# A change to a kernel

A Trainium2 kernel in raw Bass. Each change is traced through the code before it is run; then its result is given, and at the end why.

## The inputs

The reference program's inputs, by name, type and shape:

~~~text
x: float32 [8, 512, 288]
cond_1152: float32 [8, 288]
L0_cond_P: float32 [288, 64]
L0_cond_W: float32 [2016, 288]
L0_cond_b: float32 [2016]
L1_cond_w_adaln: float32 [288, 1728]
L1_cond_b_adaln: float32 [1728]
L1_cond_w_qkv: float32 [288, 864]
L1_cond_b_qkv: float32 [864]
L1_cond_w_proj: float32 [288, 288]
L1_cond_b_proj: float32 [288]
L1_cond_w_gate: float32 [288, 4]
L1_cond_w1: float32 [4, 288, 1152]
L1_cond_b1: float32 [4, 1152]
L1_cond_w2: float32 [4, 1152, 288]
L1_cond_b2: float32 [4, 288]
~~~

## The kernel

This version passes the check below. Parts that the changes do not touch are left out, as marked.

~~~python
from contextlib import ExitStack
import concourse.bass as bass
from concourse import mybir
F32 = mybir.dt.float32
F32R = mybir.dt.float32r
BF16 = mybir.dt.bfloat16
I32 = mybir.dt.int32
ALU = mybir.AluOpType
ACT = mybir.ActivationFunctionType
AX = mybir.AxisListType
NB, T, C = 8, 512, 288
NT = T // 128
D = 64
CH = 96
NCH = C // CH
NH = 16
HD = C // NH
HP = 7
MT = 5
QK_TILE = (0, 2, 3, 1, 4)
MROWS = [HP * HD] * 4 + [2 * C - 4 * HP * HD]
NPAIR = 6
KROWS = NPAIR * HD
NPART = 3
SCALE = HD ** -0.5
NE = 4
HID = 1152
HT = HID // 128
STACK = 96
XW = 256 + STACK
VW = 20
STRIP = 32
# ... lines 33 to 36 left out
WREC = 3 * 128 + 2 * 128 + 2 * C
# ... lines 38 to 48 left out
GATE_OF = (2, 5, 3, 4)
# ... lines 50 to 53 left out
def build(nc, x, condT, P, WT, bU, w_adaln, b_adaln, w_qkv, b_qkv, w_proj, b_proj, w_gate, w1, b1T, w2, b2, out):
# ... lines 55 to 58 left out
    qk_d = nc.dram_tensor("qk_scratch", (2 * NH, NPART, HD, T), BF16).ap()
    xs_d = nc.dram_tensor("slot_scratch", (NE * REG, PW), F32).ap()
    wt_d = nc.dram_tensor("split_scratch", (NE * 128, HT * WREC), F32).ap()
    with ExitStack() as ctx:
        def sb(name, shape, dt=F32, c=ctx):
            return c.enter_context(nc.sbuf_tensor(name, shape, dt))
        def sem(name):
            return ctx.enter_context(nc.semaphore(name))
        R = [ctx.enter_context(nc.psum_tensor(f"ringR{k}", [128, 512], F32)) for k in range(2)]
        ST = [ctx.enter_context(nc.psum_tensor(f"ringS{k}", [128, 2, 512], F32)) for k in range(2)]
        OB = [ctx.enter_context(nc.psum_tensor(f"bankO{k}", [128, 512], F32)) for k in range(2)]
        bank = [R[0][:], R[1][:], ST[0][:, 0], ST[0][:, 1], ST[1][:, 0], ST[1][:, 1], OB[0][:], OB[1][:]]
        ident = sb("ident", [128, 128])
# ... lines 72 to 93 left out
        wp = sb("wp", [CH, NCH, C], F32, ab)
# ... lines 95 to 98 left out
        bp = sb("bp", [128, C], F32, ab)
        xT = sb("xT", [CH, NCH, T], F32, ab)
        zT = sb("zT", [D, T], F32, ab)
        wqh = sb("wqh", [128, 3, 3 * C], F32R, ab)
        wql = sb("wql", [128, 2, 3 * C], F32R, ab)
        bqk = sb("bqk", [128, MT], F32, ab)
        bv = sb("bv", [128, C], F32, ab)
        U = sb("U", [CH, NCH, D], F32, ab)
        xin = sb("xin", [128, NT, C], F32, ab)
# ... lines 108 to 152 left out
        X2 = sb("X2", [128, NB, NT, C], F32, ab)
# ... lines 154 to 156 left out
        Va = sb("Va", [128, NT, NH, STRIP], F32, ab)
# ... lines 158 to 162 left out
        xh = sb("xh", [128, NT, XW], F32, ab)
        F = sb("F", [128, 3, T], F32, ab)
        prt = sb("prt", [128, 2, NPART, T], BF16, ab)
        Hh = sb("Hh", [128, 3, T], F32R, ab)
        Hl = sb("Hl", [128, 2, T], F32R, ab)
# ... lines 168 to 171 left out
        idf = sb("idf", [128, NT, NE], F32, ab)
        idx = sb("idx", [128, NT, NE], I32, ab)
        QF = sb("QF", [128, 2, T], F32, ab)
# ... lines 175 to 177 left out
        mTs = sb("mTs", [48, 2, 128], BF16, ab)
# ... lines 179 to 181 left out
        rot = sb("rot", [D, C], F32, ab)
        modf = sb("modf", [128, 12], F32, ab)
        modn = sb("modn", [128, 12], F32, ab)
        yt = sb("yt", [128, 2, C], F32, ab)
        lg = sb("lg", [128, NT, NE], F32, ab)
# ... lines 187 to 225 left out
 w_free w_hi w_lo m1_ps gelu ghi glo m2_ps eb_in eg sadd csel xt_ps xt_hi xt_lo apart""".split()
        S = {n: sem(n) for n in names}
# ... lines 228 to 231 left out
        parts_out = [sem(f"parts_out{k}") for k in range(2)]
# ... lines 233 to 238 left out
        def fixed(i, n):
            return isinstance(i, int) and i == n
        def parts_stored(i, m):
            return (i * (3 - m % 2) + (m // 2 + 1)) * NPART * 16
        tok = OB[1][:, 0:NT * 2 * VW].rearrange("p (t s d) -> p t s d", t=NT, s=2)
        def m1_bank(t):
            return (ST[0][:, 0, :], ST[0][:, 1, :], ST[1][:, 0, :])[t % 3]
        def m2_bank(t):
            return (R[0][:], R[1][:], OB[0][:], OB[1][:])[t]
        def behind(i, h, n, first):
# ... lines 249 to 263 stand in the diff
            engine.wait_ge(sem, value)
# ... lines 265 to 475 left out
        def _(pool):
# ... lines 477 to 582 left out
                    pool.tensor_copy(Hh[0:rows, c, :], F[0:rows, c, :]).then_inc(S["hHi"], 1)
# ... lines 584 to 587 left out
            def last_parts(i, tiles=range(MT)):
                for m in tiles:
                    pool.wait_ge(S["qkm"], i * MT + m + 1)
                    rows = MROWS[QK_TILE[m]]
                    pool.tensor_tensor(prt[0:rows, m % 2, 2, :], QF[0:rows, m % 2, :], prt[0:rows, m % 2, 1, :], ALU.subtract).then_inc(S["qkl"], 1)
# ... lines 593 to 601 left out
            def scatter(i):
# ... lines 603 to 607 left out
                for t in range(NT):
                    for e in range(NE):
                        pool.indirect_dma_start(out=xs_d, out_offset=bass.IndirectOffsetOnAxis(ap=idx[:, t, e:e + 1], axis=0),
                                                in_=pay[:, t, :], in_offset=None, bounds_check=NE * REG - 1)\
                            .then_inc(S["scat"], 16)
            def sequence(i, first=False, second=False, last=False):
# ... lines 614 to 627 stand in the diff
                    scatter(i - 2)
# ... lines 629 to 657 left out
        def _(act):
# ... lines 659 to 696 left out
            for j in range(D):
# ... lines 698 to 700 left out
                if j + 1 < D:
                    act.wait_ge(S["upd"], 3 * j + 1)
                    act.activation(a0m[:, (j + 1) % 2:(j + 1) % 2 + 1], A[:, 0, j + 1:j + 2], ACT.Identity,
                                   scale=maskge[:, j + 1:j + 2]).then_inc(S["a0"], 1)
# ... lines 705 to 707 left out
            act.activation(XX[:, 1, :], bank[3][0:D, 0:D], ACT.Copy).then_inc(S["XT_ready"], 1)
            for k in range(5):
                act.wait_ge(S["p_X"], k + 1)
                act.activation(XX[:], bank[4][0:D, 0:2 * D].rearrange("p (k j) -> p k j", k=2), ACT.Copy)\
                    .then_inc(S["XT_ready"], 1)
# ... lines 713 to 757 stand in the diff
                    act.wait_ge(S["av_ps"], i * 32 + (2 * (h - 2) + k + 1))
                act.activation(PT[:, h % 2, 2 * k:2 * k + 2, :], ST[k][:], ACT.Exp, scale=SCALE)\
                    .then_inc(S["expd"], 1)
            def av_out(i, h):
                p, half = h // 2, h % 2
                act.wait_ge(S["av_ps"], i * 32 + (2 * h + 2))
# ... lines 764 to 827 stand in the diff
                    exps(NB - 1, h, 1)
# ... lines 829 to 838 stand in the diff
            act.wait_ge(yout, NB * 16)
            def rows_hi(s, u, c):
                rows = 128 if c < 2 else STACK
# ... lines 842 to 866 left out
        def _(v):
# ... lines 868 to 969 left out
            v.tensor_scalar(U[:, 1:NCH, :], pu[:, 1:NCH, :], -1.0, None, ALU.mult).then_inc(S["U_ready"], 1)
            v.scalar_tensor_tensor(U[:, 0, :], pu[:, 0, :], -1.0, ident[0:CH, 0:D], ALU.mult, ALU.add).then_inc(S["U_ready"], 1)
            v.tensor_scalar(UT[:, D:C], bank[7][0:D, D:C], -1.0, None, ALU.mult).then_inc(S["U_ready"], 1)
            v.scalar_tensor_tensor(UT[:, 0:D], bank[7][0:D, 0:D], -1.0, ident[0:D, 0:D], ALU.mult, ALU.add)\
# ... lines 974 to 984 stand in the diff
            def xrot_mean(i):
# ... lines 986 to 1008 left out
                v.tensor_tensor(Hl[:, c, :], F[:, c, :], Hh[:, c, :].bitcast(F32), ALU.subtract).then_inc(S["hLo"], 1)
            def qk_parts(i, tiles=range(MT)):
                for m in tiles:
                    rows, s = MROWS[QK_TILE[m]], m % 2
                    v.wait_ge(S["qkF"], i * MT + m + 1)
                    v.wait_ge(S["qkh"], i * MT + m + 1)
                    v.tensor_tensor(QF[0:rows, s, :], QF[0:rows, s, :], prt[0:rows, s, 0, :], ALU.subtract)\
# ... lines 1016 to 1027 stand in the diff
                v.tensor_reduce(mx[:, q, s, t:t + 1], R[t % 2][:], AX.X, ALU.max, negate=True).then_inc(S["smax"], 1)
            def max_parts(i, q):
                v.wait_ge(S["smax"], i * 64 + 16 * (q + 1))
# ... lines 1031 to 1043 left out
            def o_out(i, p):
                v.wait_ge(S["tok_ps"], i * 8 + p + 1)
                src = tok
                v.reciprocal(rec[:, p % 2], src[:, :, :, HD]).then_inc(S["orec"], 1)
                v.wait_ge(S["orec"], i * 8 + p + 1)
                if p == 0:
                    v.wait_ge(S["oT_ps"], i * 3)
# ... lines 1051 to 1062 stand in the diff
                    v.tensor_tensor(yt[:, n, :], yt[:, n, :], gat[:], ALU.mult).then_inc(S["yg"], 1)
            def x2_sum(i, pair):
                for n in range(2):
                    t = 2 * pair + n
                    v.wait_ge(S["yg"], i * 8 + (4 * pair + n + 3))
                    v.tensor_tensor(X2[:, i, t, :], X2[:, i, t, :], yt[:, n, :], ALU.add).then_inc(S["x2_1"], 1)
            def x2_stats(i, pair):
                for t in (2 * pair, 2 * pair + 1):
                    wait_apart(v, S["x2_1"], i * NT + t + 1)
                    v.bn_stats(st6[:, 1, t, :], X2[:, i, t, :]).then_inc(S["bst2"], 1)
# ... lines 1073 to 1076 left out
            def norm_tail(i, t):
                if t == 0:
                    v.wait_ge(S["nT_ps"], i * 3)
                    fronts = i + 3 if not isinstance(i, int) else min(i + 3, NB)
# ... lines 1081 to 1083 left out
            def seq(base, per, done=0):
                n = [done]
                def step(ins):
                    n[0] += 1
                    ins.then_inc(S["lgc"], 1)
                    v.wait_ge(S["lgc"], base * per + n[0])
                return step, n
            NLG = 12
# ... lines 1092 to 1098 stand in the diff
                step(v.tensor_tensor(ties[:], src[:], bc(m12[:, kth, :].unsqueeze(2), [128, NT, NE]), ALU.is_equal))
                step(v.tensor_tensor(ties[:], ties[:], rank[:], ALU.mult))
            def first_of(i, at, ties, mask):
                step, n = seq(i, NLG, at)
# ... lines 1103 to 1127 left out
            def places(i):
                v.tensor_tensor(idf[:], msk[:], back[:, i], ALU.mult).then_inc(S["masked"], 1)
                v.wait_ge(S["masked"], i * 8 + 7)
                v.tensor_tensor(idf[:], base[:, i], idf[:], ALU.subtract).then_inc(S["masked"], 1)
                v.wait_ge(S["masked"], i * 8 + 8)
# ... lines 1133 to 1139 stand in the diff
                v.wait_ge(S["g_exp"], i + 1)
                v.tensor_scalar(m12[:, 0, :], m12[:, 3, :], 1.0, None, ALU.add).then_inc(w, 1)
# ... lines 1142 to 1154 left out
            def weights(i, part):
# ... lines 1156 to 1158 left out
                    masks(i)
                if part == 2:
# ... lines 1161 to 1216 stand in the diff
                for t in range(NT):
                    norm_front(i, t)
# ... lines 1219 to 1227 left out
            for h in range(8, NH + 3):
                if h == 8:
                    for t in range(NT):
# ... lines 1231 to 1247 stand in the diff
            x2_mean(NB - 1)
            for t in range(NT):
# ... lines 1250 to 1318 left out
        def _(pe):
# ... lines 1320 to 1440 left out
            mm(bank[7][0:D, 0:C], Y[:], VT[:], start=True, stop=True).then_inc(S["p_U"], 1)
            pe.wait_ge(S["U_ready"], 4)
            pe.wait_ge(S["rotm"], 1)
# ... lines 1444 to 1462 stand in the diff
                for c in range(2):
                    for p, q in ((lh, rh), (ll, rh), (lh, rl)):
# ... lines 1465 to 1510 stand in the diff
                if h % 4 == 0 and k == 0:
                    pe.wait_ge(m_in[h // 4 % 2], (i * 2 + (h // 8 + 1)) * 16)
                if h or not fixed(i, 0):
# ... lines 1514 to 1519 left out
            def m_av(i, halves):
                for h, k in halves:
                    if h == 0 and k == 0:
                        pe.wait_ge(S["v_sb"], i * NT + NT)
                    if k == 0 and (h >= 2 or not fixed(i, 0)):
                        pe.wait_ge(S["avT"], i * NH + (h - 1))
                    pe.wait_ge(S["expd"], i * 32 + (2 * h + k + 1))
                for n in range(2):
                    for h, k in halves:
                        kt, at = 2 * k + n, 64 * (h % 2) + STRIP * n
                        last = mm(OB[0][at:at + STRIP, :], Va[:, kt, h, :], PT[:, h % 2, kt, :], start=(k == 0), stop=(k == 1))
                        if n == 1:
                            last.then_inc(S["av_ps"], 1)
# ... lines 1533 to 1566 stand in the diff
                        last = mm(r[:, t * NE:(t + 1) * NE], F[0:rows, c, t * 128:(t + 1) * 128], wg[0:rows, c, :],
                                  start=(c == 0), stop=(c == 2))
# ... lines 1569 to 1635 stand in the diff
                    m_tok(NB - 1, (h - 3) // 2)
                if h < NH:
                    m_shifted(NB - 1, h, 0)
                if h - 2 < NH:
                    m_av_step(NB - 1, h - 2)
                if h < NH:
# ... lines 1642 to 1656 stand in the diff
            mm(ring(0, S["table"], 1)[:, 0:NE], ones[:], acc[:, NT, :], start=True, stop=True).then_inc(S["cnt_ps"], 1)
            pe.wait_ge(S["table"], 1)
            def rows_in(s, u, c):
# ... lines 1660 to 1663 left out
                width = 128 if c < 2 else STACK
# ... lines 1665 to 1728 left out
~~~

## The check

Each version is built for the chip and then run in the instruction-level simulator with its race detector on. The run must end, and the outputs must be finite and agree with the reference within bounds. A version can fail by a data race, a semaphore race, a deadlock, NaN or inf, wrong values, a read of memory that it has not written, or a refusal by the build. The simulator fills memory that was never written with NaN and refuses most reads of bytes that still belong to an earlier tile.

## Change 1, to the kernel above

~~~diff
--- before.py
+++ after.py
@@ -249,15 +249,28 @@
             return (i, h - n) if h >= n else None if first else (i - 1, h - n + NH)
         def quad_before(i, h):
             return (i, h // 4 - 1) if h else (i - 1, 3)
-        XT_AT, Z_AT, DELTA_AT, NORM_AT, HT_AT, HLO_AT = 1, 3, 5, 7, 8, 10
-        QK_AT = {11: (0, 1), 12: (2,), 13: (3, 4)}
-        V_AT = 9
-        OT_AT, NORM2_AT = 11, 15
-        PROJ_AT = {12: (0, 1), 14: (2, 3)}
-        NT_AT, GATE_AT, TOP_AT, ROUTE_AT = 2, 4, 5, 8
-        QK_STEP = {(12, 0): 0, (12, 1): 1, (13, 0): 2, (14, 0): 3, (14, 1): 4}
+        A_, B_, C_, D_ = range(4)
+        XT_AT = {(0, C_): 0, (1, A_): 1, (1, B_): 2}
+        NT_AT = {(1, C_): 0, (2, B_): 1, (2, C_): 2}
+        Z_AT, GATE_AT, ROUTE_AT = (3, A_), (3, C_), (10, C_)
+        DELTA_AT = {(4, C_): 0, (5, A_): 1, (5, B_): 2, (5, C_): 3}
+        HT_AT = {(8, C_): 0, (8, D_): 1, (9, A_): 2}
+        V_AT = {(9, B_): 0, (9, C_): 1, (9, D_): 2, (10, A_): 3}
+        OT_AT = {(10, D_): 0, (11, B_): 1, (12, D_): 2}
+        QK_AT = {(11, A_): 0, (11, C_): 1, (12, C_): 2, (13, A_): 3, (13, C_): 4}
+        PROJ_AT = {(13, B_): 0, (13, D_): 1, (14, C_): 2, (14, D_): 3}
+        TOK_AT = {(h, B_ if h == 10 else A_) for h in range(0, NH, 2)}
+        MT_AT = {(h, B_) for h in range(0, NH, 4)}
+        STATS_AT, NORM_AT, TOP_AT, SHARE_AT, HLO_AT = 6, 7, 5, 8, 10
+        QK_STEP = {(11, 2): 0, (12, 0): 1, (13, 0): 2, (13, 2): 3, (14, 0): 4}
+        QK_LAST = {11: (0,), 12: (1,), 13: (2, 3), 14: (4,)}
+        MODULATE_AT, SPLIT_AT, NORM2_AT = 2, 8, 15
         UNIT_AT = {3: 0, 5: 1, 8: 2, 9: 3}
         XT_STEP = (5, 6, 7)
+        def side_bank(k, alone):
+            return R[k % 2] if alone else OB[1]
+        def ends(i):
+            return fixed(i, NB - 1) or fixed(i, NB - 2)
         def unit_no(i, e):
             return len(LATE) * NE + i * NE + e
         def wait_apart(engine, sem, value):
@@ -614,14 +627,14 @@
                 for h in range(NH):
                     if h in UNIT_AT and not last:
                         split_unit(unit_no(i, UNIT_AT[h]), UNIT_AT[h])
-                    if h == NT_AT and not (first or second):
+                    if h == MODULATE_AT and not (first or second):
                         modulate(i - 2)
-                    if h == DELTA_AT + 1 and not last:
+                    if h == STATS_AT and not last:
                         eps_pow(i + 1, 0, S["mvf"], S["rstd_f"], S["var_eps"])
-                    if h == HT_AT and not last:
+                    if h == SPLIT_AT and not last:
                         split_front(i + 1)
-                    if h in QK_AT and not last:
-                        last_parts(i + 1, QK_AT[h])
+                    if h in QK_LAST and not last:
+                        last_parts(i + 1, QK_LAST[h])
                     if h == NORM2_AT and not first:
                         eps_pow(i - 1, 1, S["mvn"], S["rstd_n"], S["var_eps2"])
                 if not (first or second):
@@ -713,45 +726,43 @@
             for b in range(NB):
                 act.wait_ge(S["p_rot"], b + 1)
                 act.activation(Gs[:, b, :], bank[b][0:D, 0:C], ACT.Copy).then_inc(S["rot_ready"], 1)
-            def xT_out(i):
-                for c in range(NCH):
-                    act.wait_ge(S["xT_ps"], i * 3 + c + 1)
-                    act.activation(xT[:, c, :], R[c % 2][0:CH, :], ACT.Copy).then_inc(S["xT_sb"], 1)
+            def xT_out(i, c):
+                act.wait_ge(S["xT_ps"], i * 3 + c + 1)
+                act.activation(xT[:, c, :], side_bank(c, fixed(i, 0))[0:CH, :], ACT.Copy).then_inc(S["xT_sb"], 1)
             def z_out(i):
                 act.wait_ge(S["z_ps"], i + 1)
-                act.activation(zT[:], R[1][0:D, :], ACT.Copy).then_inc(S["z_sb"], 1)
-            def hT_out(i, nosplit=False):
-                act.wait_ge(S["ld_modf"], i * 16 + 16)
-                for c in range(3):
-                    rows = 128 if c < 2 else STACK
-                    act.wait_ge(S["hT_ps"], i * 3 + c + 1)
-                    if c == 0 and not fixed(i, 0):
-                        act.wait_ge(S["hHi"], i * 4)
-                        act.wait_ge(S["hLo"], i * 2)
-                        if not fixed(i, 1):
-                            act.wait_ge(S["gl_ps"], i - 2)
-                    act.activation(F[0:rows, c, :], R[c % 2][0:rows, :], ACT.Identity, scale=modf[0:rows, 3 + c:4 + c],
-                                   bias=modf[0:rows, c:c + 1]).then_inc(S["hF"], 1)
-            def qk_out(i, tiles=range(MT)):
-                for m in tiles:
-                    g = QK_TILE[m]
-                    rows = MROWS[g]
-                    act.wait_ge(S["qk_ps"], i * MT + m + 1)
-                    if m >= 2:
-                        act.wait_ge(S["qkl"], i * MT + (m - 1))
-                        act.wait_ge(parts_out[m % 2], parts_stored(i, m - 2))
-                    elif not fixed(i, 0):
-                        act.wait_ge(S["qkl"], i * MT)
-                        act.wait_ge(parts_out[m % 2], parts_stored(i - 1, 4 - m % 2))
-                    src = R[(m + 1) % 2][0:rows, :]
-                    act.activation(QF[0:rows, m % 2, :], src, ACT.Identity, bias=bqk[0:rows, g:g + 1]).then_inc(S["qkF"], 1)
-                    act.activation(prt[0:rows, m % 2, 0, :], src, ACT.Identity, bias=bqk[0:rows, g:g + 1])\
-                        .then_inc(S["qkh"], 1)
+                act.activation(zT[:], side_bank(1, fixed(i, 0))[0:D, :], ACT.Copy).then_inc(S["z_sb"], 1)
+            def hT_out(i, c):
+                rows = 128 if c < 2 else STACK
+                if c == 0:
+                    act.wait_ge(S["ld_modf"], i * 16 + 16)
+                act.wait_ge(S["hT_ps"], i * 3 + c + 1)
+                if c == 0 and not fixed(i, 0):
+                    act.wait_ge(S["hHi"], i * 4)
+                    act.wait_ge(S["hLo"], i * 2)
+                    if not fixed(i, 1):
+                        act.wait_ge(S["gl_ps"], i - 2)
+                act.activation(F[0:rows, c, :], side_bank(c, fixed(i, 0))[0:rows, :], ACT.Identity, scale=modf[0:rows, 3 + c:4 + c],
+                               bias=modf[0:rows, c:c + 1]).then_inc(S["hF"], 1)
+            def qk_out(i, m):
+                g = QK_TILE[m]
+                rows = MROWS[g]
+                act.wait_ge(S["qk_ps"], i * MT + m + 1)
+                if m >= 2:
+                    act.wait_ge(S["qkl"], i * MT + (m - 1))
+                    act.wait_ge(parts_out[m % 2], parts_stored(i, m - 2))
+                elif not fixed(i, 0):
+                    act.wait_ge(S["qkl"], i * MT)
+                    act.wait_ge(parts_out[m % 2], parts_stored(i - 1, 4 - m % 2))
+                src = side_bank(m + 1, fixed(i, 0))[0:rows, :]
+                act.activation(QF[0:rows, m % 2, :], src, ACT.Identity, bias=bqk[0:rows, g:g + 1]).then_inc(S["qkF"], 1)
+                act.activation(prt[0:rows, m % 2, 0, :], src, ACT.Identity, bias=bqk[0:rows, g:g + 1])\
+                    .then_inc(S["qkh"], 1)
             def mT_out(i, q):
                 act.wait_ge(S["mT_ps"], i * 4 + q + 1)
                 if q >= 2 or not fixed(i, 0):
                     act.wait_ge(m_in[q % 2], (i * 2 + q // 2) * 16)
-                act.activation(mTs[:, q % 2, :], R[0][0:48, 0:64].bitcast(BF16), ACT.Copy).then_inc(S["mT_sb"], 1)
+                act.activation(mTs[:, q % 2, :], OB[1][0:48, 0:64].bitcast(BF16), ACT.Copy).then_inc(S["mT_sb"], 1)
             def exps(i, h, k):
                 act.wait_ge(S["st_ps"], i * 32 + (2 * h + k + 1))
                 if h >= 2 or not fixed(i, 0):
@@ -764,64 +775,73 @@
                 if half == 0 and (p or not fixed(i, 0)):
                     act.wait_ge(S["tok_ps"], i * 8 + p)
                 act.activation(oTh[64 * half:64 * half + 64, :], OB[0][64 * half:64 * half + 64, :], ACT.Copy).then_inc(S["avT"], 1)
-            def oT_out(i):
-                for c in range(NCH):
-                    act.wait_ge(S["oT_ps"], i * 3 + c + 1)
-                    act.activation(xT[:, c, :], R[c % 2][0:CH, :], ACT.Copy).then_inc(S["oT_sb"], 1)
-            def nT_out(i):
-                act.wait_ge(S["ld_modn"], i * 16 + 16)
-                for c in range(3):
-                    rows = 128 if c < 2 else STACK
-                    act.wait_ge(S["nT_ps"], i * 3 + c + 1)
-                    if c == 0:
-                        act.wait_ge(S["gl_ps"], i)
-                        fronts = i + 3 if not isinstance(i, int) else min(i + 3, NB)
-                        act.wait_ge(S["hHi"], fronts * 4)
-                        act.wait_ge(S["hLo"], fronts * 2)
-                    act.activation(F[0:rows, c, :], R[c % 2][0:rows, :], ACT.Identity,
-                                   scale=modn[0:rows, 9 + c:10 + c], bias=modn[0:rows, 6 + c:7 + c]).then_inc(S["nF"], 1)
+            def oT_out(i, c):
+                act.wait_ge(S["oT_ps"], i * 3 + c + 1)
+                act.activation(xT[:, c, :], side_bank(c, fixed(i, NB - 1))[0:CH, :], ACT.Copy).then_inc(S["oT_sb"], 1)
+            def nT_out(i, c):
+                rows = 128 if c < 2 else STACK
+                if c == 0:
+                    act.wait_ge(S["ld_modn"], i * 16 + 16)
+                act.wait_ge(S["nT_ps"], i * 3 + c + 1)
+                if c == 0:
+                    act.wait_ge(S["gl_ps"], i)
+                    fronts = i + 3 if not isinstance(i, int) else min(i + 3, NB)
+                    act.wait_ge(S["hHi"], fronts * 4)
+                    act.wait_ge(S["hLo"], fronts * 2)
+                act.activation(F[0:rows, c, :], side_bank(c, ends(i))[0:rows, :], ACT.Identity,
+                               scale=modn[0:rows, 9 + c:10 + c], bias=modn[0:rows, 6 + c:7 + c]).then_inc(S["nF"], 1)
             def gate_exp(i):
                 act.wait_ge(S["top"], i + 1)
                 act.activation(m12[:, 3, :], m12[:, 2, :], ACT.Exp).then_inc(S["g_exp"], 1)
+            def aside(i, h, at, first, second, last):
+                here = (h, at)
+                if here in MT_AT and (h or not first):
+                    mT_out(*quad_before(i, h))
+                if here in XT_AT and not last:
+                    xT_out(i + 1, XT_AT[here])
+                if here in NT_AT and not (first or second):
+                    nT_out(i - 2, NT_AT[here])
+                if here == Z_AT and not last:
+                    z_out(i + 1)
+                if here in HT_AT and not last:
+                    hT_out(i + 1, HT_AT[here])
+                if here in OT_AT and not first:
+                    oT_out(i - 1, OT_AT[here])
+                if here in QK_AT and not last:
+                    qk_out(i + 1, QK_AT[here])
             def sequence(i, first=False, second=False, last=False):
+                turn = (first, second, last)
                 for h in range(NH):
                     if h == TOP_AT + 1 and not (first or second):
                         gate_exp(i - 2)
                     st, av = behind(i, h, 8, first), behind(i, h, 10, first)
                     if st:
                         exps(*st, 0)
+                    aside(i, h, A_, *turn)
+                    if av:
+                        av_out(*av)
+                    aside(i, h, B_, *turn)
                     if st:
                         exps(*st, 1)
-                    if av:
-                        av_out(*av)
-                    if h % 4 == 0 and (h or not first):
-                        mT_out(*quad_before(i, h))
-                    if h == XT_AT and not last:
-                        xT_out(i + 1)
-                    if h == NT_AT and not (first or second):
-                        nT_out(i - 2)
-                    if h == Z_AT and not last:
-                        z_out(i + 1)
-                    if h == HT_AT and not last:
-                        hT_out(i + 1)
-                    if h == OT_AT and not first:
-                        oT_out(i - 1)
-                    if h in QK_AT and not last:
-                        qk_out(i + 1, QK_AT[h])
-            xT_out(0)
+                    aside(i, h, C_, *turn)
+                    aside(i, h, D_, *turn)
+            for c in range(NCH):
+                xT_out(0, c)
             z_out(0)
             act.wait_ge(S["rot_out"], 16)
             act.wait_ge(S["ld_misc"], 16 * (5 + MT))
             act.wait_ge(S["wq_split"], 3)
-            hT_out(0)
-            qk_out(0)
+            for c in range(3):
+                hT_out(0, c)
+            for m in range(MT):
+                qk_out(0, m)
             sequence(0, first=True)
             sequence(1, second=True)
             with act.Fori(2, NB - 1) as i:
                 sequence(i)
             sequence(NB - 1, last=True)
             for h in range(8, NH + 2):
-                if h == 8 + GATE_AT + 1:
+                if h == 13:
                     gate_exp(NB - 2)
                 if h < NH:
                     exps(NB - 1, h, 0)
@@ -829,10 +849,13 @@
                 av_out(NB - 1, h - 2)
                 if h == 8:
                     mT_out(NB - 1, 3)
-                if h == 8 + NT_AT:
-                    nT_out(NB - 2)
-            oT_out(NB - 1)
-            nT_out(NB - 1)
+                if h == 10:
+                    for c in range(3):
+                        nT_out(NB - 2, c)
+            for c in range(NCH):
+                oT_out(NB - 1, c)
+            for c in range(3):
+                nT_out(NB - 1, c)
             gate_exp(NB - 1)
             act.wait_ge(S["table"], 1)
             act.wait_ge(S["scat"], NB * NT * NE * 16)
@@ -974,11 +997,11 @@
                 .then_inc(S["U_ready"], 1)
             v.wait_ge(S["rot_out"], 16)
             v.wait_ge(S["vones"], 2)
-            def xrot(i):
-                v.wait_ge(S["ld_x"], i * 16 + 16)
-                for t in range(NT):
-                    v.wait_ge(S["delta_ps"], i * NT + t + 1)
-                    v.tensor_tensor(X2[:, i, t, :], R[t % 2][:, 0:C], xin[:, t, :], ALU.add).then_inc(S["xrot"], 1)
+            def xrot(i, t):
+                if t == 0:
+                    v.wait_ge(S["ld_x"], i * 16 + 16)
+                v.wait_ge(S["delta_ps"], i * NT + t + 1)
+                v.tensor_tensor(X2[:, i, t, :], side_bank(t, fixed(i, 0))[:, 0:C], xin[:, t, :], ALU.add).then_inc(S["xrot"], 1)
             def xrot_stats(i, t):
                 wait_apart(v, S["xrot"], i * NT + t + 1)
                 v.bn_stats(st6[:, 0, t, :], X2[:, i, t, :]).then_inc(S["bst"], 1)
@@ -1016,12 +1039,12 @@
                         .then_inc(S["qkr"], 1)
                     v.wait_ge(S["qkr"], i * MT + m + 1)
                     v.tensor_copy(prt[0:rows, s, 1, :], QF[0:rows, s, :]).then_inc(S["qkm"], 1)
-            def v_out(i):
-                v.wait_ge(S["av_ps"], i * 32)
-                for t in range(NT):
-                    v.wait_ge(S["v_ps"], i * NT + t + 1)
-                    v.tensor_tensor(Va[:, t, :, 0:HD], R[t % 2][:, 0:C].rearrange("p (h d) -> p h d", h=NH),
-                                    bv[:].rearrange("p (h d) -> p h d", h=NH), ALU.add).then_inc(S["v_sb"], 1)
+            def v_out(i, t):
+                if t == 0:
+                    v.wait_ge(S["av_ps"], i * 32)
+                v.wait_ge(S["v_ps"], i * NT + t + 1)
+                v.tensor_tensor(Va[:, t, :, 0:HD], OB[1][:, 0:C].rearrange("p (h d) -> p h d", h=NH),
+                                bv[:].rearrange("p (h d) -> p h d", h=NH), ALU.add).then_inc(S["v_sb"], 1)
             def maximum(i, h, t):
                 q, s = h // 4, h % 4
                 v.wait_ge(S["s_ps"], i * 64 + (4 * h + t + 1))
@@ -1051,12 +1074,11 @@
                 v.tensor_tensor(o[:, :, 2 * p * HD:2 * (p + 1) * HD].rearrange("p t (s d) -> p t s d", s=2),
                                 src[:, :, :, 0:HD], bc(rec[:, p % 2].unsqueeze(3), [128, NT, 2, HD]), ALU.mult)\
                     .then_inc(S["o_sb"], 1)
-            def x2_in(i, pair):
-                if pair == 0:
+            def x2_in(i, t):
+                if t == 0:
                     v.wait_ge(S["ld_gat"], i * 16 + 16)
-                for t in (2 * pair, 2 * pair + 1):
-                    v.wait_ge(S["proj_ps"], i * NT + t + 1)
-                    v.tensor_tensor(yt[:, t % 2, :], R[t % 2][:, 0:C], bp[:], ALU.add).then_inc(S["yg"], 1)
+                v.wait_ge(S["proj_ps"], i * NT + t + 1)
+                v.tensor_tensor(yt[:, t % 2, :], side_bank(t, fixed(i, NB - 1))[:, 0:C], bp[:], ALU.add).then_inc(S["yg"], 1)
             def x2_gate(i, pair):
                 for n in range(2):
                     v.wait_ge(S["yg"], i * 8 + (4 * pair + n + 1))
@@ -1092,7 +1114,7 @@
             def gate_read(i):
                 step, n = seq(i, NLG)
                 v.wait_ge(S["gl_ps"], i + 1)
-                step(v.tensor_copy(lg[:], R[0][:, 0:NT * NE].rearrange("p (t e) -> p t e", t=NT)))
+                step(v.tensor_copy(lg[:], side_bank(0, ends(i))[:, 0:NT * NE].rearrange("p (t e) -> p t e", t=NT)))
             def best(i, at, kth, src, ties):
                 step, n = seq(i, NLG, at)
                 step(v.tensor_reduce(m12[:, kth, :], src[:], AX.X, ALU.max))
@@ -1133,7 +1155,7 @@
                 v.wait_ge(S["rt_ps"], i + 1)
                 if not fixed(i, 0):
                     v.wait_ge(S["scat"], i * (NT * NE * 16))
-                v.tensor_tensor(idx[:], R[1][:, 0:NT * NE].rearrange("p (t e) -> p t e", t=NT), idf[:], ALU.add)\
+                v.tensor_tensor(idx[:], side_bank(1, ends(i))[:, 0:NT * NE].rearrange("p (t e) -> p t e", t=NT), idf[:], ALU.add)\
                     .then_inc(S["idx"], 1)
             def shares(i):
                 w = S["cw_ready"]
@@ -1161,56 +1183,62 @@
                     shares(i)
                 if part == 3:
                     shares_out(i)
+            def aside(i, h, at, first, second, last):
+                here = (h, at)
+                if here in TOK_AT:
+                    if h in (12, 14):
+                        o_out(i, (h - 12) // 2)
+                    elif not first:
+                        o_out(i - 1, h // 2 + 2)
+                if here == GATE_AT and not (first or second):
+                    gate_read(i - 2)
+                if here in DELTA_AT and not last:
+                    xrot(i + 1, DELTA_AT[here])
+                if here in V_AT:
+                    v_out(i, V_AT[here])
+                if here == ROUTE_AT and not (first or second):
+                    places(i - 2)
+                if here in PROJ_AT and not first:
+                    x2_in(i - 1, PROJ_AT[here])
             def between(i, h, t, first, second, last):
                 routed = not (first or second)
                 if h == 0 and routed:
                     norm_tail(i - 2, t)
                 if h == TOP_AT and routed:
                     experts(i - 2, t)
-                if h == DELTA_AT + 1 and not last:
+                if h == STATS_AT and not last:
                     xrot_stats(i + 1, t)
                 if h == NORM_AT and not last:
                     norm_front(i + 1, t)
-                if h == ROUTE_AT and routed:
+                if h == SHARE_AT and routed:
                     weights(i - 2, t)
-                if h == ROUTE_AT + 1 and t == 0 and routed:
-                    places(i - 2)
                 if h == HLO_AT and t >= 2 and not last:
                     h_lo(i + 1, t - 2)
                 if (h, t) in QK_STEP and not last:
                     qk_parts(i + 1, (QK_STEP[h, t],))
-                if h in (13, 15) and not first:
+                if h in (14, 15) and not first:
                     if t == 0:
-                        x2_gate(i - 1, (h - 13) // 2)
+                        x2_gate(i - 1, h - 14)
                     if t == 1:
-                        x2_sum(i - 1, (h - 13) // 2)
+                        x2_sum(i - 1, h - 14)
                     if t == 2:
-                        x2_stats(i - 1, (h - 13) // 2)
+                        x2_stats(i - 1, h - 14)
             def sequence(i, first=False, second=False, last=False):
+                turn = (first, second, last)
                 for h in range(NH):
                     for t in range(NT):
                         maximum(i, h, t)
-                        between(i, h, t, first, second, last)
+                        between(i, h, t, *turn)
+                        aside(i, h, t, *turn)
                     if h % 4 == 3:
                         max_parts(i, h // 4)
-                    if h in (12, 14):
-                        o_out(i, (h - 12) // 2)
-                    if h % 2 == 0 and h <= 10 and not first:
-                        o_out(i - 1, h // 2 + 2)
-                    if h == GATE_AT and not (first or second):
-                        gate_read(i - 2)
-                    if h == DELTA_AT and not last:
-                        xrot(i + 1)
-                    if h == DELTA_AT + 1 and not last:
+                    if h == STATS_AT and not last:
                         xrot_mean(i + 1)
-                    if h == V_AT:
-                        v_out(i)
-                    if h in PROJ_AT and not first:
-                        x2_in(i - 1, (h - 12) // 2)
                     if h == NORM2_AT and not first:
                         x2_mean(i - 1)
             def fronts(i):
-                xrot(i)
+                for t in range(NT):
+                    xrot(i, t)
                 for t in range(NT):
                     xrot_stats(i, t)
                 xrot_mean(i)
@@ -1231,17 +1259,18 @@
                         norm_tail(NB - 2, t)
                 if h % 2 == 0:
                     o_out(NB - 1, h // 2 - 2)
-                if h == 8 + GATE_AT:
+                if h == 12:
                     gate_read(NB - 2)
                     for part in range(4):
                         experts(NB - 2, part)
-                if h == 8 + GATE_AT + 2:
+                if h == 14:
                     for part in range(4):
                         weights(NB - 2, part)
-                if h == 8 + ROUTE_AT:
+                if h == 16:
                     places(NB - 2)
             for pair in range(2):
-                x2_in(NB - 1, pair)
+                x2_in(NB - 1, 2 * pair)
+                x2_in(NB - 1, 2 * pair + 1)
                 x2_gate(NB - 1, pair)
                 x2_sum(NB - 1, pair)
                 x2_stats(NB - 1, pair)
@@ -1444,19 +1473,20 @@
             for b in range(NB):
                 mm(bank[b][0:D, 0:C], RT[:, b, :], UT[:], start=True, stop=True).then_inc(S["p_rot"], 1)
             pe.wait_ge(S["rot_ready"], NB)
-            read = [None, None]
+            read = [None, None, None]
             def ring(k, done, value):
-                if read[k % 2] is not None:
-                    pe.wait_ge(*read[k % 2])
-                read[k % 2] = (done, value)
-                return R[k % 2]
-            def transposed(i, src, width, ps, readers):
-                for c in range(3):
-                    rows = min(width, (XW if width == 128 else C) - c * width)
-                    r = ring(c, readers, i * 3 + c + 1)
-                    for t in range(NT):
-                        last = pe.transpose(r[0:rows, t * 128:(t + 1) * 128], src[:, t, c * width:c * width + rows], ident[:])
-                    last.then_inc(ps, 1)
+                if read[k] is not None:
+                    pe.wait_ge(*read[k])
+                read[k] = (done, value)
+                return (R[0], R[1], OB[1])[k]
+            def aside_bank(k, alone, done, value):
+                return ring(k % 2 if alone else 2, done, value)
+            def transposed(i, c, src, width, alone, ps, readers):
+                rows = min(width, (XW if width == 128 else C) - c * width)
+                r = aside_bank(c, alone, readers, i * 3 + c + 1)
+                for t in range(NT):
+                    last = pe.transpose(r[0:rows, t * 128:(t + 1) * 128], src[:, t, c * width:c * width + rows], ident[:])
+                last.then_inc(ps, 1)
             def split_mm(dst, left, right, n):
                 (lh, ll), (rh, rl) = left, right
                 k = 0
@@ -1465,46 +1495,47 @@
                         mm(dst, p(c), q(c), start=(k == 0), stop=False)
                         k += 1
                 return mm(dst, lh(2), rh(2), start=False, stop=True)
-            def f_xT(i):
-                pe.wait_ge(S["ld_x"], i * 16 + 16)
-                transposed(i, xin, CH, S["xT_ps"], S["xT_sb"])
+            def f_xT(i, c):
+                if c == 0:
+                    pe.wait_ge(S["ld_x"], i * 16 + 16)
+                transposed(i, c, xin, CH, fixed(i, 0), S["xT_ps"], S["xT_sb"])
             def f_z(i):
                 pe.wait_ge(S["xT_sb"], i * 3 + 3)
-                r = ring(1, S["z_sb"], i + 1)
+                r = aside_bank(1, fixed(i, 0), S["z_sb"], i + 1)
                 for c in range(NCH):
                     last = mm(r[0:D, :], U[:, c, :], xT[:, c, :], start=(c == 0), stop=(c == NCH - 1))
                 last.then_inc(S["z_ps"], 1)
-            def f_delta(i):
-                pe.wait_ge(S["z_sb"], i + 1)
-                pe.wait_ge(S["ld_rot"], i * 16 + 16)
-                for t in range(NT):
-                    r = ring(t, S["xrot"], i * NT + t + 1)
-                    mm(r[:, 0:C], zT[:, t * 128:(t + 1) * 128], rot[:], start=True, stop=True).then_inc(S["delta_ps"], 1)
-            def f_hT(i):
-                pe.wait_ge(S["xh_f1"], i * 8 + 8)
-                transposed(i, xh, 128, S["hT_ps"], S["hF"])
-            def f_qk(i, tiles=range(MT)):
-                pe.wait_ge(S["hHi"], i * 4 + 4)
-                pe.wait_ge(S["hLo"], i * 2 + 2)
-                for m in tiles:
-                    g = QK_TILE[m]
-                    rows = MROWS[g]
-                    cols = slice(g * HP * HD, g * HP * HD + rows)
-                    r = ring(m + 1, S["qkh"], i * MT + m + 1)
-                    split_mm(r[0:rows, :],
-                             (lambda c: wqh[0:128 if c < 2 else STACK, c, cols], lambda c: wql[:, c, cols]),
-                             (lambda c: Hh[0:128 if c < 2 else STACK, c, :], lambda c: Hl[:, c, :]), 512)\
-                        .then_inc(S["qk_ps"], 1)
-            def m_v(i):
-                for t in range(NT):
-                    tok = slice(t * 128, (t + 1) * 128)
-                    r = ring(t, S["v_sb"], i * NT + t + 1)
-                    split_mm(r[:, 0:C],
-                             (lambda c: Hh[0:128 if c < 2 else STACK, c, tok], lambda c: Hl[:, c, tok]),
-                             (lambda c: wqh[0:128 if c < 2 else STACK, c, 2 * C:3 * C], lambda c: wql[:, c, 2 * C:3 * C]), C)\
-                        .then_inc(S["v_ps"], 1)
+            def f_delta(i, t):
+                if t == 0:
+                    pe.wait_ge(S["z_sb"], i + 1)
+                    pe.wait_ge(S["ld_rot"], i * 16 + 16)
+                r = aside_bank(t, fixed(i, 0), S["xrot"], i * NT + t + 1)
+                mm(r[:, 0:C], zT[:, t * 128:(t + 1) * 128], rot[:], start=True, stop=True).then_inc(S["delta_ps"], 1)
+            def f_hT(i, c):
+                if c == 0:
+                    pe.wait_ge(S["xh_f1"], i * 8 + 8)
+                transposed(i, c, xh, 128, fixed(i, 0), S["hT_ps"], S["hF"])
+            def f_qk(i, m):
+                if m == 0:
+                    pe.wait_ge(S["hHi"], i * 4 + 4)
+                    pe.wait_ge(S["hLo"], i * 2 + 2)
+                g = QK_TILE[m]
+                rows = MROWS[g]
+                cols = slice(g * HP * HD, g * HP * HD + rows)
+                r = aside_bank(m + 1, fixed(i, 0), S["qkh"], i * MT + m + 1)
+                split_mm(r[0:rows, :],
+                         (lambda c: wqh[0:128 if c < 2 else STACK, c, cols], lambda c: wql[:, c, cols]),
+                         (lambda c: Hh[0:128 if c < 2 else STACK, c, :], lambda c: Hl[:, c, :]), 512)\
+                    .then_inc(S["qk_ps"], 1)
+            def m_v(i, t):
+                tok = slice(t * 128, (t + 1) * 128)
+                r = ring(2, S["v_sb"], i * NT + t + 1)
+                split_mm(r[:, 0:C],
+                         (lambda c: Hh[0:128 if c < 2 else STACK, c, tok], lambda c: Hl[:, c, tok]),
+                         (lambda c: wqh[0:128 if c < 2 else STACK, c, 2 * C:3 * C], lambda c: wql[:, c, 2 * C:3 * C]), C)\
+                    .then_inc(S["v_ps"], 1)
             def m_scores(i, h, t):
-                r = ring(t, S["smax"], i * 64 + (4 * h + t + 1))
+                r = ring(t % 2, S["smax"], i * 64 + (4 * h + t + 1))
                 mm(r[:], Qs[0:KROWS, h, t * 128:(t + 1) * 128], Ks[0:KROWS, h, :], start=True, stop=True)\
                     .then_inc(S["s_ps"], 1)
             def m_shifted(i, h, k):
@@ -1533,34 +1564,35 @@
             def m_av_step(i, h):
                 m_av(i, ((h, 1), (h + 1, 0)) if h + 1 < NH else ((h, 1),))
             def m_tok(i, p):
-                if p or not fixed(i, 0):
-                    pe.wait_ge(S["o_sb"], i * 8 + p)
+                ring(2, S["o_sb"], i * 8 + p + 1)
                 wait_apart(pe, S["avT"], i * NH + (2 * p + 2))
                 for t in range(NT):
                     last = mm(tok[:, t, :, :], oTh[:, t * 128:(t + 1) * 128], pick[:], start=True, stop=True)
                 last.then_inc(S["tok_ps"], 1)
             def m_mT(i, q):
                 pe.wait_ge(S["mparts"], i * 16 + 4 * q + 4)
-                r = ring(0, S["mT_sb"], i * 4 + q + 1)
+                r = ring(2, S["mT_sb"], i * 4 + q + 1)
                 pe.sem_inc(S["apart"], 1)
                 pe.transpose(r[0:48, 0:64].bitcast(BF16), mp[:].rearrange("p k n -> p (k n)"), identb[:])\
                     .then_inc(S["mT_ps"], 1)
-            def t_oT(i):
-                pe.wait_ge(S["o_sb"], i * 8 + 8)
-                transposed(i, o, CH, S["oT_ps"], S["oT_sb"])
-            def t_proj(i, tiles=range(NT)):
-                pe.wait_ge(S["oT_sb"], i * 3 + 3)
-                for t in tiles:
-                    r = ring(t, S["yg"], i * 8 + (4 * (t // 2) + t % 2 + 1))
-                    for c in range(NCH):
-                        last = mm(r[:, 0:C], xT[:, c, t * 128:(t + 1) * 128], wp[:, c, :], start=(c == 0), stop=(c == NCH - 1))
-                    last.then_inc(S["proj_ps"], 1)
-            def t_nT(i):
-                pe.wait_ge(S["xh_n"], i * 8 + 8)
-                transposed(i, xh, 128, S["nT_ps"], S["nF"])
+            def t_oT(i, c):
+                if c == 0:
+                    pe.wait_ge(S["o_sb"], i * 8 + 8)
+                transposed(i, c, o, CH, fixed(i, NB - 1), S["oT_ps"], S["oT_sb"])
+            def t_proj(i, t):
+                if t == 0:
+                    pe.wait_ge(S["oT_sb"], i * 3 + 3)
+                r = aside_bank(t, fixed(i, NB - 1), S["yg"], i * 8 + (4 * (t // 2) + t % 2 + 1))
+                for c in range(NCH):
+                    last = mm(r[:, 0:C], xT[:, c, t * 128:(t + 1) * 128], wp[:, c, :], start=(c == 0), stop=(c == NCH - 1))
+                last.then_inc(S["proj_ps"], 1)
+            def t_nT(i, c):
+                if c == 0:
+                    pe.wait_ge(S["xh_n"], i * 8 + 8)
+                transposed(i, c, xh, 128, ends(i), S["nT_ps"], S["nF"])
             def t_gate(i):
                 pe.wait_ge(S["nF"], i * 3 + 3)
-                r = ring(0, S["lgc"], i * 12 + 1)
+                r = aside_bank(0, ends(i), S["lgc"], i * 12 + 1)
                 for t in range(NT):
                     for c in range(3):
                         rows = 128 if c < 2 else 32
@@ -1569,67 +1601,83 @@
                 last.then_inc(S["gl_ps"], 1)
             def t_route(i):
                 pe.wait_ge(S["masked"], i * 8 + 6)
-                r = ring(1, S["idx"], i + 1)
+                r = aside_bank(1, ends(i), S["idx"], i + 1)
                 mm(r[:, 0:NT * NE], ltri[:], msk[:].rearrange("p t e -> p (t e)"), start=True, stop=False)
                 mm(r[:, 0:NT * NE], ones[:], acc[:, 0:NT, :].rearrange("p t e -> p (t e)"), start=False, stop=True)\
                     .then_inc(S["rt_ps"], 1)
+            def aside(i, h, at, first, second, last):
+                here = (h, at)
+                tk = behind(i, h, 11, first)
+                if here in TOK_AT and tk:
+                    m_tok(tk[0], tk[1] // 2)
+                if here in MT_AT and (h or not first):
+                    m_mT(*quad_before(i, h))
+                if here in XT_AT and not last:
+                    f_xT(i + 1, XT_AT[here])
+                if here in NT_AT and not (first or second):
+                    t_nT(i - 2, NT_AT[here])
+                if here == Z_AT and not last:
+                    f_z(i + 1)
+                if here == GATE_AT and not (first or second):
+                    t_gate(i - 2)
+                if here in DELTA_AT and not last:
+                    f_delta(i + 1, DELTA_AT[here])
+                if here in HT_AT and not last:
+                    f_hT(i + 1, HT_AT[here])
+                if here in V_AT:
+                    m_v(i, V_AT[here])
+                if here == ROUTE_AT and not (first or second):
+                    t_route(i - 2)
+                if here in OT_AT and not first:
+                    t_oT(i - 1, OT_AT[here])
+                if here in QK_AT and not last:
+                    f_qk(i + 1, QK_AT[here])
+                if here in PROJ_AT and not first:
+                    t_proj(i - 1, PROJ_AT[here])
             def sequence(i, first=False, second=False, last=False):
+                turn = (first, second, last)
                 for h in range(NH):
-                    st, av, tk = (behind(i, h, n, first) for n in (8, 10, 11))
+                    st, av = behind(i, h, 8, first), behind(i, h, 10, first)
                     if h % 4 == 0:
                         pe.wait_ge(qin[h // 4], (i + 1) * 144)
-                    if av and av[1] == 0:
-                        m_av(av[0], ((0, 0),))
                     m_scores(i, h, 0)
                     if st:
                         m_shifted(*st, 0)
+                    aside(i, h, A_, *turn)
                     m_scores(i, h, 1)
-                    if tk and h % 2 == 0:
-                        m_tok(tk[0], tk[1] // 2)
+                    if av and av[1] == 0:
+                        m_av(av[0], ((0, 0),))
                     if av:
                         m_av_step(*av)
+                    aside(i, h, B_, *turn)
                     m_scores(i, h, 2)
                     if st:
                         m_shifted(*st, 1)
+                    aside(i, h, C_, *turn)
                     m_scores(i, h, 3)
-                    if h % 4 == 0 and (h or not first):
-                        m_mT(*quad_before(i, h))
-                    if h == XT_AT and not last:
-                        f_xT(i + 1)
-                    if h == NT_AT and not (first or second):
-                        t_nT(i - 2)
-                    if h == Z_AT and not last:
-                        f_z(i + 1)
-                    if h == DELTA_AT and not last:
-                        f_delta(i + 1)
-                    if h == GATE_AT and not (first or second):
-                        t_gate(i - 2)
-                    if h == HT_AT and not last:
-                        f_hT(i + 1)
-                    if h == ROUTE_AT and not (first or second):
-                        t_route(i - 2)
-                    if h == V_AT:
-                        m_v(i)
-                    if h == OT_AT and not first:
-                        t_oT(i - 1)
-                    if h in QK_AT and not last:
-                        f_qk(i + 1, QK_AT[h])
-                    if h in PROJ_AT and not first:
-                        t_proj(i - 1, PROJ_AT[h])
-            f_xT(0)
+                    aside(i, h, D_, *turn)
+            for c in range(NCH):
+                f_xT(0, c)
             f_z(0)
             pe.wait_ge(S["wq_split"], 3)
             pe.wait_ge(S["ld_misc"], 16 * (5 + MT))
-            f_delta(0)
-            f_hT(0)
-            f_qk(0)
+            for t in range(NT):
+                f_delta(0, t)
+            for c in range(3):
+                f_hT(0, c)
+            for m in range(MT):
+                f_qk(0, m)
             pe.wait_ge(S["kones"], 1)
+            def scores_left(i):
+                read[0:2] = [(S["smax"], i * 64 - 1), (S["smax"], i * 64)]
             sequence(0, first=True)
             sequence(1, second=True)
             with pe.Fori(2, NB - 1) as i:
-                read[:] = [(S["smax"], i * 64 - 1), (S["smax"], i * 64)]
+                scores_left(i)
+                read[2] = (S["yg"], (i - 2) * 8 + 6)
                 sequence(i)
-            read[:] = [(S["smax"], (NB - 1) * 64 - 1), (S["smax"], (NB - 1) * 64)]
+            scores_left(NB - 1)
+            read[2] = (S["yg"], (NB - 3) * 8 + 6)
             sequence(NB - 1, last=True)
             for h in range(8, NH + 3):
                 if h % 2 == 0:
@@ -1642,15 +1690,19 @@
                     m_shifted(NB - 1, h, 1)
                 if h == 8:
                     m_mT(NB - 1, 3)
-                if h == 8 + NT_AT:
-                    t_nT(NB - 2)
-                if h == 8 + GATE_AT:
+                if h == 10:
+                    for c in range(3):
+                        t_nT(NB - 2, c)
+                if h == 12:
                     t_gate(NB - 2)
-                if h == 8 + ROUTE_AT:
+                if h == 16:
                     t_route(NB - 2)
-            t_oT(NB - 1)
-            t_proj(NB - 1)
-            t_nT(NB - 1)
+            for c in range(NCH):
+                t_oT(NB - 1, c)
+            for t in range(NT):
+                t_proj(NB - 1, t)
+            for c in range(3):
+                t_nT(NB - 1, c)
             t_gate(NB - 1)
             t_route(NB - 1)
             pe.wait_ge(S["idx"], NB)
~~~

### Trace

1. Hunks, in diff order.
   - Schedule constants become (head, slot) keys; `side_bank` and `ends` are new.
   - Pool: the step names change, and `QK_LAST` splits `last_parts`.
   - Act: `xT_out`, `hT_out`, `qk_out`, `oT_out`, `nT_out` become per-piece. They read `OB[1]`, or `R` at the two ends. `mT_out` reads `OB[1]`, `av_out` moves ahead of the second `exps`, and `aside` is added.
   - Vector: `xrot`, `v_out`, `x2_in` become per-tile. `gate_read` and `places` read `side_bank`, `o_out` moves into `aside`, and gate/sum/stats move to heads 14 and 15.
   - PE: `ring` has three entries, (R[0], R[1], OB[1]). `m_tok` and `m_mT` use entry 2, an `aside` is added after each score tile's slot, and `read[2]` is preset at the start of the loop body and before the last image.
   - Tails: numbers are spelled out in place of the constants.

2. Do the writer and reader of each side bank agree? `f_xT`, `f_z`, `f_delta`, `f_hT`, `f_qk` use `fixed(i, 0)` on both sides. `t_oT` and `t_proj` use `fixed(i, NB - 1)` on both sides. nT, gate and route use `ends(i)` on both. `m_v` and `m_mT` use entry 2, and their readers take `OB[1]`. In the tail, NB-2's nT runs on R both in PE (`ring(k % 2 ...)`) and in `nT_out`. The banks match.

3. Is `read[2]` at the loop start the true last use? The last aside of a sequence is `(14, D_): 3`, that is `t_proj(i - 1, 3)`, whose reader value is (i-1)*8 + 4 + 1 + 1. Seen from the next sequence, this is (i-2)*8+6, as written. For the last image, (NB-3)*8+6 follows in the same way. `scores_left` gives 64i-1 and 64i, matching 4*15+3 = 63 and 64 for tiles 2 and 3. The presets are right.

4. Does moving `av_out` before the second exp starve anything? `exps(h, 1)` waits for `av_ps` of (h-2, 1). PE issues that in `m_av_step` before `m_shifted(*st, 1)`, and `av_out(h-2)` waits for the same count. Both come from the PE's current step, ahead of aside B, so no cycle arises here.

5. Is `yt` overwritten while it is still read? Vector at h=14: gate at t=0 (yg 3, 4), sum at t=1, `x2_stats` at t=2 waiting for `x2_1` of tiles 0 and 1, then `x2_in(2)` at slot C. The stats waits sit between the sums' reads and the new write of `yt[:, 0]`. The yg numbering 1,2,3,4,5,6,7,8 also holds. That one is closed by `wait_apart(v, S["x2_1"], ...)`.

6. V: `v_out(i, 0)` waits `av_ps` >= 32i. PE at h=9 runs `m_av_step` for head 15 of i-1 before aside B, where `m_v(i, 0)` stands. At h=10, `m_v(i, 3)` is at A and `m_av(i, (0,0))` comes after it, so `v_sb` can reach 4i+4. In the same step `m_tok(i-1, 7)` is at B, and Act's `av_out(i, 0)` waits for it; PE reaches it without needing that `av_out`. Order is consistent.

7. Next, the `o` buffer between `o_out` and `t_oT`. The lines are `OT_AT = {(10, D_): 0, (11, B_): 1, (12, D_): 2}`, and in Vector's aside `if h in (12, 14): o_out(i, (h - 12) // 2)` under `TOK_AT`, which holds (12, A_). `o_out` has `if p == 0: v.wait_ge(S["oT_ps"], i * 3)` before the multiply that increments `o_sb`. Question: does PE finish `t_oT(i-1, 2)` without needing Vector to pass (12, A)?

8. Run sequence(0): the wait is `oT_ps` >= 0, which passes. Image 0's `o_out(0, 0)` and `(0, 1)` run at 12 and 14. No `t_oT` is issued, since `first` is set.

9. Run sequence(1). (10, B): `m_tok(0, 7)`, and `o_out(0, 7)` brings `o_sb` to 8. (10, D): `t_oT(0, 0)`, `oT_ps` = 1. (11, B): `t_oT(0, 1)`, `oT_ps` = 2. Head 12: PE issues `m_scores(1, 12, 0)`, `m_shifted`, then at A `m_tok(1, 0)`, leaving `read[2] = (o_sb, 1*8+0+1 = 9)`. Vector does `maximum(12, 0)`, `between(12, 0)`, then `o_out(1, 0)`. `tok_ps` = 9 arrives, the reciprocal runs, and then Vector waits `oT_ps` >= 3 with 2 reached.

10. PE continues: `m_scores(12, 1)` needs `smax` of (11, 3), already given. The av step runs. Aside B at 12 is `m_mT(1, 2)`: its `ring(2, S["mT_sb"], ...)` first waits `read[2]`, that is `o_sb` >= 9. Only the multiply in `o_out(1, 0)` gives that increment, and Vector stands in front of it. `t_oT(0, 2)`, which would bring `oT_ps` to 3, is at (12, D), later in the PE stream.

11. Can any other path release it? `oT_ps` is incremented only by `transposed` called from `t_oT`, and once per c. If the ring wait were passed, `m_scores(12, 3)` would still wait `smax` of (12, 1), that is `maximum(12, 1)`, which Vector runs after aside A. The Trainium skill gives Vector a strict FIFO and lets PE reorder only weight loads ahead of matmuls, so no stream can step around its wait. The cycle is closed twice over. In the kernel before the change, all three `t_oT` pieces stood at head 11 and `o_out(i, 0)` after all maxima of head 12, so this wait was satisfied.

12. Remaining places, briefly. QK: `qk_parts(0)` at (11, 2) follows Act's (11, A), and `qk_parts(4)` at (14, 0) follows (13, C). Gate: `gate_read` at (3, C), experts at 5 and `gate_exp` at 6 are in order. Route: masks come within `weights` at 8, and `t_route` with `places` at (10, C). Nothing else stalls. The code after `rows_in` is partly left out.

13. Forecast: in sequence(1), head 12, Vector waits for `oT_ps` 3 while PE waits for `o_sb` 9. This holds on every schedule, and no fault that would come before it was found. A deadlock is expected.

Verdict before the run: it deadlocks (chance of passing: 2 in 100).

### Result

The version deadlocked.

~~~text
DeadlockException: Deadlock detected!
simulate(): machine quiescent with 13 timeline(s) still parked — deadlock:
  Core 0: PE waits for DVE, DVE waits for PE.
  The program has branches, so an instruction said to be still to come may never run.
  Core 0: PE is stuck at I-10220 (EventSemaphore, just before kernel.py:1576): o_sb (Sem182) is 8 and must be >= 9. DVE I-6384 (TensorTensor, kernel.py:1074) would add 1, but DVE is stuck at it; 23 more instructions would add to it.
  Core 0: DVE is stuck at I-6384 (TensorTensor, kernel.py:1074): oT_ps (Sem183) is 2 and must be >= 3. PE I-10241 (Matmult, kernel.py:1488) would add 1, but comes 16 instructions after I-10220, where PE is stuck; 9 more instructions would add to it.
  Core 0: SP is stuck at I-5
~~~

## Trying a fix

Steps 9 and 10 found this: kernel.py:1576 is the ring wait of m_mT(1, 2), with o_sb at 8 of 9; kernel.py:1074 is o_out(1, 0), with oT_ps at 2 of 3. Piece 2 in OT_AT has to come before (12, A_); slot (11, D_) is free.

~~~diff
--- before.py
+++ after.py
@@ -257,5 +257,5 @@
         HT_AT = {(8, C_): 0, (8, D_): 1, (9, A_): 2}
         V_AT = {(9, B_): 0, (9, C_): 1, (9, D_): 2, (10, A_): 3}
-        OT_AT = {(10, D_): 0, (11, B_): 1, (12, D_): 2}
+        OT_AT = {(10, D_): 0, (11, B_): 1, (11, D_): 2}
         QK_AT = {(11, A_): 0, (11, C_): 1, (12, C_): 2, (13, A_): 3, (13, C_): 4}
         PROJ_AT = {(13, B_): 0, (13, D_): 1, (14, C_): 2, (14, D_): 3}
~~~

PE and Act share OT_AT, so both move piece 2 behind QK piece 1 at (11, C_) and before the token product at (12, A_). Its ring wait needs only qkh from Act, and oT_ps then reaches 3 before Vector waits. Bank, values and the order of pieces stay. The risk is a second fault that the deadlock hid, in the left-out SP stream or in the tail. Chance of passing: 74 in 100.

The patched version passed the check.

The pass confirms that the patched order ends with correct values in the simulator; the patched version was not run on a chip. The patch cures the fault and gives up only the third transpose's place in head 12. The forecast's "needs only qkh from Act" is false for the last image: with `last` set no QK piece is issued, so at (11, D_) the ring entry is piece 1's `oT_sb`, also given by Act.

## Why change 1 failed

The deciding rule comes from the code: a wait must not depend on an instruction queued behind another wait that depends on it.

In the kernel before the change, all three pieces were issued at head 11 and `o_out(i, 0)` came after all of head 12's maxima.

The Trainium skill's page on debugging hangs lists unsatisfiable semaphore waits as a cause of hangs, so a chip would likely hang too (not run).

The trace in hindsight. The forecast of a deadlock was right, and steps 7 to 10 decided it. Step 11's second closure, `m_scores(12, 3)` waiting for `smax` of (12, 1), also follows from the code, but the message does not show it, as PE stops earlier at `m_mT`. Step 12's route check rests on `masks` and `weights`, partly left out. The patched version, which differs only in `OT_AT`, settles for the simulator the doubts closed in steps 2 to 6 and 12.

To carry over. When per-piece work is spread over slots of in-order engine streams, check for each semaphore wait, those for buffer reuse included, that the producer of its last count is issued before any wait in that producer's stream that depends on the waiting instruction.
